# A change to a kernel

A Trainium2 kernel in raw Bass. Each change is traced through the code before it is run; then its result is given, and at the end why.

## The inputs

From the reference program:

~~~python
kernel_name = 'mk_gps_d1_gnn_r8_bff6d9'
~~~

The reference program's inputs, by name, type and shape:

~~~text
x: float32 [384, 1024]
src: int32 [12288]
dst: int32 [12288]
edge_type_5: int32 [12288]
L0_gnn_edge_type_weights: float32 [4]
L0_gnn_wq: float32 [1024, 1024]
L0_gnn_bq: float32 [1024]
L0_gnn_wk: float32 [1024, 1024]
L0_gnn_bk: float32 [1024]
L0_gnn_wv: float32 [1024, 1024]
L0_gnn_bv: float32 [1024]
L0_gnn_wiq: float32 [1024, 1024]
L0_gnn_biq: float32 [1024]
L0_gnn_wik: float32 [1024, 1024]
L0_gnn_bik: float32 [1024]
L0_gnn_wiv: float32 [1024, 1024]
L0_gnn_biv: float32 [1024]
L0_gnn_wo: float32 [1024, 1024]
L0_gnn_bo: float32 [1024]
L0_mix_Wq: float32 [1024, 1024]
L0_mix_bq: float32 [1024]
L0_mix_Wk: float32 [1024, 1024]
L0_mix_bk: float32 [1024]
L0_mix_Wv: float32 [1024, 1024]
L0_mix_bv: float32 [1024]
L0_mix_Wo: float32 [1024, 1024]
L0_mix_bo: float32 [1024]
L0_ffn_base_W: float32 [1024, 1024]
L0_ffn_base_b: float32 [1024]
L0_ffn_disc_mu: float32 [8, 1024]
L0_ffn_disc_sigma: float32 [8, 1024]
L0_ffn_down_W: float32 [8, 1024, 64]
L0_ffn_down_b: float32 [8, 64]
L0_ffn_up_W: float32 [8, 64, 1024]
L0_ffn_up_b: float32 [8, 1024]
L0_ffn_conv_W: float32 [8, 1024, 1024]
L0_ffn_conv_b: float32 [8, 1024]
~~~

## The kernel

This version passes the check below. Parts that the changes do not touch are left out, as marked.

~~~python
from contextlib import ExitStack
import concourse.bass as bass
from concourse import mybir
F32 = mybir.dt.float32
F32R = mybir.dt.float32r
I32 = mybir.dt.int32
U32 = mybir.dt.uint32
ALU = mybir.AluOpType
ACT = mybir.ActivationFunctionType
X = mybir.AxisListType.X
ds = bass.ds
P = 128
N = 384
D = 1024
NT = N // P
KB = D // P
HD = 64
HALF = 512
E = 12288
CH = E // P
CJ = 3
STEPS = CH // CJ
STREAMS = 4
DEEP = CH // STREAMS
DEAD = 262144.0
EXPERTS = 8
R = 64
EPS = 1e-5
SCALE = 1.0 / HD ** 0.5
ABSENT = -1e30
SLOTS = 3
A_BASE = [4 * m for m in range(4)]
JOBS = 40
def slot_use(r):
    return r % SLOTS, (16, 16, 0)[r % SLOTS] + r // SLOTS
V2_JOBS = ((0, 1, 2, 3), (5, 6, 7, 8))
K2_FIRST = 4
def pair_jobs(j):
    first = 9 + 4 * j
    return first, first + (j < KB - 1), first + 1 + (j < KB - 1), first + 2 + (j < KB - 1)
TAIL = [slot_use(JOBS + b) for b in range(32)]
E_AT = [16, 17, 18, 19, 20, 21, 22, 26]
V_AT = [23, 24, 25, 27, 28, 29, 30, 31]
DVE_SPLITS = (25, 28, 30, 31)
C_USES, E_USES, V_USES = TAIL[:16], [TAIL[i] for i in E_AT], [TAIL[i] for i in V_AT]
SCORE_BANKS = ((2, 3, 4), (5, 6, 2))
TURN_BANKS = ((2, 3, 4), (5, 6, 2))
V2_BANKS = ((2, 3, 4), (5, 6, 7))
C_BANKS = ((3, 4, 1), (0, 5, 2))
E_BANKS = ((4, 5, 3), (0, 1, 2))
LN_BANKS = (6, 0, 2)
C_ID, C_TRI, C_ONES, C_EIDX, C_ONE, C_ALL = 0, 128, 256, 384, 392, 520
def gps_layer(nc, x, out, weights, conv, down, upT, up_b, down_b, conv_b, disc, bias_cols,
              rows, edge_weights, edge_rows, edge_cols, consts):
    with ExitStack() as ctx:
        def sb(name, shape, dt):
            return ctx.enter_context(nc.sbuf_tensor(name, shape, dt))
        def sem(name):
            return ctx.enter_context(nc.semaphore(name))
        key_dram = nc.dram_tensor("key_dram", [CH, P], F32, kind="Internal").ap()
        tables = [nc.dram_tensor(f"table{g}", [N * N, 1], F32, kind="Internal").ap() for g in range(STREAMS)]
        raw = [sb(f"raw{s}", [P, D], F32) for s in range(SLOTS)]
        w_hi = [sb(f"w_hi{s}", [P, D], F32R) for s in range(SLOTS)]
        w_lo = [sb(f"w_lo{s}", [P, D], F32R) for s in range(SLOTS)]
        xT = [sb(f"xT_{c}", [P, KB, N], F32R) for c in ("hi", "lo")]
# ... lines 66 to 71 left out
        U = sb("U", [P, 6 * D], F32)
        x_rows = U[:, 0:NT * D].rearrange("p (t d) -> p t d", t=NT)
        xn_rows = U[:, NT * D:2 * NT * D].rearrange("p (t d) -> p t d", t=NT)
# ... lines 75 to 89 left out
        cst = sb("cst", [P, C_ALL], F32)
# ... lines 91 to 95 left out
        bias = sb("bias", [P, 9 * KB], F32)
# ... lines 97 to 110 left out
        stats = sb("stats", [P, NT, 2, 6], F32)
        mv = sb("mv", [P, NT, 2], F32)
        rstd = sb("rstd", [P, 4, NT], F32)
# ... lines 114 to 118 left out
        PS = ctx.enter_context(nc.psum_tensor("PS", [P, 8, HALF], F32))
# ... lines 120 to 146 left out
        cst_in = sem("cst_in")
        const_in = sem("const_in")
        ew_in = sem("ew_in")
        edges_in = sem("edges_in")
        x_in = [sem(f"x_in{t}") for t in range(NT)]
        key_out = sem("key_out")
        key_calc = sem("key_calc")
        key_in = [sem(f"key_in{s}") for s in range(2)]
        prep = sem("prep")
        aprep = sem("aprep")
        norm_step = sem("norm_step")
        var_ready = sem("var_ready")
        rstd_guess = sem("rstd_guess")
        rstd_ready = sem("rstd_ready")
        xn_ready = sem("xn_ready")
        xn_mid = sem("xn_mid")
        xt_turned = sem("xt_turned")
        xt_hi = sem("xt_hi")
        xt_done = sem("xt_done")
        evac_hi = sem("evac_hi")
        bank_free = [sem(f"bank_free{s}") for s in range(2)]
        dup_ready = sem("dup_ready")
        where_ready = sem("where_ready")
        blanked = sem("blanked")
        blank_ready = sem("blank_ready")
# ... lines 172 to 212 left out
        x2_turned = sem("x2_turned")
# ... lines 214 to 234 left out
        y_done = sem("y_done")
        y_ready = sem("y_ready")
        stored = sem("stored")
        block = ctx.enter_context(nc.Block())
        @block.sync
        def _(sp):
            def load_weights(slot, use, src):
                sp.wait_ge(lo_ready[slot], use + 1)
                sp.dma_start(raw[slot][:], src).then_inc(w_in[slot], 16)
            for t in range(NT):
                sp.dma_start(x_rows[:, t, :], x[t * P:(t + 1) * P, :]).then_inc(x_in[t], 16)
            for m in range(4):
                with sp.Fori(0, KB // 2) as i:
                    for s in range(2):
                        load_weights(s, A_BASE[m] + i, weights[ds(i * 2 + (8 * m + s), 1)]
                                     .rearrange("a p n -> (a p) n"))
                    for s in range(2):
                        sp.wait_ge(key_out, 16)
                        sp.wait_ge(xt_done, NT)
                        sp.wait_ge(where_ready, i * 2 + (8 * m + s + 1))
                        sp.dma_start(key_row[:, s, :],
                                     key_dram[ds(i * 2 * CJ + CJ * (8 * m + s), CJ), :]
                                     .rearrange("c e -> (c e)").partition_broadcast(P)
                                     ).then_inc(key_in[s], 16)
            for r in range(JOBS):
                load_weights(*slot_use(r), weights[32 + r])
            for b, (s, use) in enumerate(C_USES + E_USES[:7]):
                load_weights(s, use, weights[72 + b])
            sp.wait_ge(idx_ready, 1)
            expert = sp.value_load(pick_i[0:1, 0:1], min_val=0, max_val=EXPERTS - 1)
            sp.dma_start(raw_down, down[ds(expert, 1)].rearrange("a p k r -> (a p) k r")).then_inc(small_in, 16)
            sp.dma_start(raw_up, upT[ds(expert, 1)].rearrange("a p k r -> (a p) k r")).then_inc(small_in, 16)
            sp.dma_start(raw_upb, up_b[ds(expert, 1)].rearrange("a p k -> (a p) k")).then_inc(small_in, 16)
            sp.dma_start(raw_downb[0:R, :], down_b[ds(expert, 1)].rearrange("a r o -> (a r) o")).then_inc(small_in, 16)
            for b, (s, use) in enumerate(V_USES):
                if b == 3:
                    sp.dma_start(conv_row, conv_b[ds(expert, 1)].rearrange("a d -> (a d)").partition_broadcast(P)
                                 ).then_inc(convb_in, 16)
                    load_weights(*E_USES[7], weights[72 + 23])
                load_weights(s, use, conv[ds(expert * 8 + b, 1)].rearrange("a p n -> (a p) n"))
            for half in range(2):
                c = slice(half * HALF, (half + 1) * HALF)
                for t in range(NT):
                    sp.wait_ge(y_ready, half * NT + t + 1)
                    sp.dma_start(out[t * P:(t + 1) * P, c], x_rows[:, t, c]).then_inc(stored, 16)
            sp.wait_ge(stored, 16 * 2 * NT)
        @block.gpsimd
        def _(pool):
            def split_lo(slot, use):
                pool.wait_ge(hi_ready[slot], use + 1)
                pool.tensor_tensor(w_lo[slot][:], raw[slot][:], w_hi[slot][:].bitcast(F32),
                                   ALU.subtract).then_inc(lo_ready[slot], 1)
            given = [(lo_ready[s], 1) for s in range(SLOTS)] + [(w_used[s], 1) for s in range(SLOTS)] + [
                (where_ready, 2), (bank_free[0], 1), (bank_free[1], 1), (score_read, 1),
                (mixv_ready, 1), (mix_ready, 1), (o_summed, 1)]
            for n, (s, k) in enumerate(given):
                pool.memset(tiny[:, n:n + 1], 0.0).then_inc(s, k)
            pool.memset(Q2[:, 0:2 * NT, :], ABSENT).then_inc(blanked, 1)
            pool.wait_ge(key_calc, 1)
            pool.dma_start(key_dram, erow[:, 0:P]).then_inc(key_out, 16)
            pool.wait_ge(blank_ready, 3)
            for g in range(STREAMS):
                pool.dma_start(tables[g].rearrange("(t p n) o -> p t (n o)", t=NT, p=P),
                               blank[1 if g else 0]).then_inc(scattered[g], 16)
            for k in range(CH):
                pool.wait_ge(where_ready, k // CJ + 3)
                pool.wait_ge(scattered[k % STREAMS], 16 * (k // STREAMS + 1))
                pool.indirect_dma_start(
                    tables[k % STREAMS], bass.IndirectOffsetOnAxis(ap=where[:, k:k + 1], axis=0),
                    evalue[:, k:k + 1], None, bounds_check=N * N - 1,
                    oob_is_err=False).then_inc(scattered[k % STREAMS], 16)
            for g, into in enumerate([mask[:]] + later):
                pool.wait_ge(scattered[g], 16 * (DEEP + 1))
                pool.dma_start(into, tables[g].rearrange("(t p n) o -> p t (n o)", t=NT, p=P)).then_inc(mask_in, 16)
            pool.wait_ge(ql_ready, KB)
            pool.dma_start(row_bo, rows.partition_broadcast(P)).then_inc(rows_in, 16)
            pool.wait_ge(ol_ready, KB)
            pool.wait_ge(ml_ready, KB)
            pool.dma_start(x_rows, x.rearrange("(t p) d -> p t d", p=P)).then_inc(xr_in, 16)
            for b in range(2, 32):
                if b not in DVE_SPLITS:
                    split_lo(*TAIL[b])
        @block.scalar
        def _(act):
            def split_hi(slot, use):
                act.wait_ge(w_in[slot], use * 16 + 16)
                act.wait_ge(w_used[slot], use + 1)
                act.activation(w_hi[slot][:], raw[slot][:], ACT.Copy).then_inc(hi_ready[slot], 1)
            def guess_rstd(n):
                t = n % NT
                act.wait_ge(var_ready, n + 1)
                act.activation(rstd[:, 1, t:t + 1], rstd[:, 0, t:t + 1], ACT.Sqrt).then_inc(rstd_guess, 1)
            def norm_rows(which, done):
                guess_rstd(NT * which)
                if which:
                    split_hi(*E_USES[1])
                guess_rstd(NT * which + 1)
                act.wait_ge(rstd_ready, NT * which + 2)
                act.activation(xn_rows[:, 1, :], x_rows[:, 1, :], ACT.Identity, scale=rstd[:, 2, 1:2],
                               bias=rstd[:, 3, 1:2]).then_inc(done, 1)
                guess_rstd(NT * which + 2)
            def turned(t):
                b = LN_BANKS[t]
                return PS[:, b:b + 2, :].rearrange("p b (k n) -> p (b k) n", k=4), slice(t * P, (t + 1) * P)
            act.dma_start(ew[:], edge_weights.partition_broadcast(P)).then_inc(ew_in, 16)
            act.dma_start(cst[:], consts).then_inc(cst_in, 16)
            act.dma_start(erow_i, edge_rows).then_inc(edges_in, 16)
            act.dma_start(ecol_i, edge_cols).then_inc(edges_in, 16)
            act.dma_start(bias[:], bias_cols).then_inc(const_in, 16)
            act.dma_start(disc_in[:], disc).then_inc(const_in, 16)
            norm_rows(0, xn_mid)
            split_hi(0, 0)
            for t in range(NT):
                act.wait_ge(xt_turned, t + 1)
                src, r = turned(t)
                act.activation(xT[0][:, :, r], src, ACT.Copy).then_inc(xt_hi, 1)
            act.wait_ge(prep, 3)
            act.activation(ew_t[:, 0:4], ew_t[:, 0:4], ACT.Exp).then_inc(aprep, 1)
            act.wait_ge(aprep, 1)
            act.activation(ew_t[:, 0:4], ew_t[:, 0:4], ACT.Ln, bias=1.0).then_inc(aprep, 1)
            act.wait_ge(const_in, 32)
            for m in range(4):
                dst = [T0, T1, T2, Q2][m]
                if m == 3:
                    for g in range(STREAMS):
                        act.wait_ge(scattered[g], 16)
                with act.Fori(0, KB // 2) as i:
                    for s in range(2):
                        split_hi(1 - s, A_BASE[m] + i + s)
                        act.wait_ge(w_used[s], A_BASE[m] + i + 2)
                        plain = m == 3
                        act.activation((dst if plain else dst[0])[:, ds(i * 2 + s, 1), :]
                                       .rearrange("p a n -> p (a n)"), PS[:, s, 0:N], ACT.Identity,
                                       bias=bias[:, ds(i * 2 + (8 * m + s), 1)]
                                       ).then_inc(bank_free[s] if plain else evac_hi, 1)
                if m == 0:
                    act.wait_ge(cst_in, 16)
                    act.activation(head_ones[:], cst[:, C_ONES:C_ONES + P], ACT.Copy).then_inc(aprep, 1)
            def v2_out(half):
                slot, use = slot_use(V2_JOBS[half][3])
                act.wait_ge(w_used[slot], use + 2)
                for t in range(NT):
                    act.activation(v2_rows[:, t, half * HALF:(half + 1) * HALF], PS[:, V2_BANKS[half][t], :],
                                   ACT.Copy).then_inc(v_copied, 1)
            def k2_hi(j, r):
                slot, use = slot_use(r)
                act.wait_ge(w_used[slot], use + 2)
                act.activation(k_part[0], PS[:, 0, 0:N], ACT.Identity,
                               bias=bias[:, 4 * KB + j:4 * KB + j + 1]).then_inc(kh_ready, 1)
            def q2_hi(j):
                act.activation(q_part[0][:], Q2[:, j, :], ACT.Copy).then_inc(qh_ready, 1)
            for r in range(9):
                split_hi(*slot_use(r + 1))
# ... lines 388 to 396 left out
            def pair(j):
# ... lines 398 to 400 left out
                def turned_hi(h):
                    for t in range(NT):
                        act.wait_ge(prob_turned, j * 6 + (3 * h + t + 1))
                        act.activation(probT[0][:, t, :], PS[:, TURN_BANKS[h][t], 0:N], ACT.Copy).then_inc(pT_hi, 1)
                def exps(h):
                    act.wait_ge(nmax_ready, j * 2 + (h + 1))
                    for t in range(NT):
                        act.activation(prob[:, h, t, :], prob[:, h, t, :], ACT.Exp, bias=nmax[:, h, t:t + 1],
                                       scale=SCALE, accum_out=ssum[:, h, t:t + 1]).then_inc(exp_done, 1)
                def square(dst, bank, n, r):
                    slot, use = slot_use(r)
                    act.wait_ge(w_used[slot], use + 2)
                    act.activation(dst, PS[:, bank, 0:N], ACT.Square,
                                   bias=bias[:, n * KB + j:n * KB + j + 1]).then_inc(sq_done, 1)
# ... lines 415 to 440 left out
                act.wait_ge(sq_summed, j + 1)
                act.activation(sq_q, sq_q, ACT.Exp, scale=-0.5).then_inc(feat_exp, 1)
                act.wait_ge(feat_exp, j + 1)
                act.activation(feat[0], sq_q, ACT.Copy).then_inc(feat_hi, 1)
                split_hi(*ahead[3])
                slot, use = slot_use(rv)
# ... lines 447 to 449 left out
                act.activation(mix_v, PS[:, 1, 0:N], ACT.Identity,
                               bias=bias[:, 8 * KB + j:8 * KB + j + 1]).then_inc(mixv_ready, 1)
            def pv_copy(j, h):
                act.wait_ge(pv_done, j * 2 + (h + 1))
                rows_in_psum = slice(64 * (1 - h), 64 * (1 - h) + 64)
                act.activation(pv_low[64 * h:64 * h + 64, :], PS[rows_in_psum, 7, 0:N],
                               ACT.Copy).then_inc(pv_copied, 1)
            def mix_hi(j):
                act.wait_ge(mix_ready, j + 2)
                act.activation(T2[0][:, j, :], mix_v, ACT.Copy).then_inc(mh_ready, 1)
            def out_hi(j):
                act.wait_ge(o_summed, j * 2 + 3)
                act.activation(T0[0][:, j, :], attn_o, ACT.Copy).then_inc(oh_ready, 1)
            for j in range(KB):
                pair(j)
            pv_copy(KB - 1, 1)
            mix_hi(KB - 1)
            out_hi(KB - 1)
            for b in range(2, 17):
                split_hi(*TAIL[b])
            norm_rows(1, x2n_mid)
            for t in range(NT):
                act.wait_ge(x2_turned, t + 1)
                src, r = turned(t)
                act.activation(xT[0][:, :, r], src, ACT.Copy).then_inc(x2_hi, 1)
            for t in range(NT):
                act.wait_ge(x2_done, t + 1)
                src, r = turned(t)
                act.activation(xn_T[:, :, r], src, ACT.Copy).then_inc(x2_copied, 1)
            for b in range(18, 30):
                split_hi(*TAIL[b])
            act.wait_ge(hdown_done, 1)
            act.activation(h_low[0:R, :], PS[R:2 * R, 7, 0:N], ACT.Copy).then_inc(hlow_ready, 1)
            act.wait_ge(h_step, 2)
            act.activation(hT[0][0:R, :], h_sum[0:R, :], ACT.Copy).then_inc(hT_hi, 1)
            split_hi(*TAIL[30])
            act.wait_ge(w_used[V_USES[3][0]], V_USES[3][1] + 2)
            act.activation(pc[0][:, 0:HALF], PS[:, 6, :], ACT.Copy).then_inc(pc_hi, 1)
            split_hi(*TAIL[31])
            act.wait_ge(w_used[V_USES[7][0]], V_USES[7][1] + 2)
            act.activation(pc[0][:, HALF:D], PS[:, 7, :], ACT.Copy).then_inc(pc_hi, 1)
        @block.vector
        def _(dve):
            normed = [0]
            def step(ins):
                normed[0] += 1
                ins.then_inc(norm_step, 1)
                dve.wait_ge(norm_step, normed[0])
            def row_stats(which, t):
                for c in range(2):
                    dve.bn_stats(stats[:, t, c, :], x_rows[:, t, c * HALF:(c + 1) * HALF]).then_inc(norm_step, 1)
                normed[0] += 2
                dve.wait_ge(norm_step, normed[0])
                step(dve.bn_aggr(mv[:, t, :], stats[:, t, :, :].rearrange("p c s -> p (c s)")))
                dve.tensor_scalar(rstd[:, 0, t:t + 1], mv[:, t, 1:2], EPS, None, ALU.add).then_inc(var_ready, 1)
            def row_norm(which, t, done):
                v, y, z, m = (rstd[:, c, t:t + 1] for c in range(4))
                dve.wait_ge(rstd_guess, NT * which + t + 1)
                step(dve.reciprocal(y, y))
                step(dve.tensor_tensor(z, y, y, ALU.mult))
                step(dve.tensor_tensor(z, z, v, ALU.mult))
                step(dve.tensor_scalar(z, z, -0.5, 1.5, ALU.mult, ALU.add))
                step(dve.tensor_tensor(z, z, y, ALU.mult))
                dve.scalar_tensor_tensor(out=m, in0=mv[:, t, 0:1], scalar=-1.0, in1=z,
                                         op0=ALU.mult, op1=ALU.mult).then_inc(rstd_ready, 1)
                if t != 1:
                    dve.tensor_scalar(xn_rows[:, t, :], x_rows[:, t, :], mv[:, t, 0:1], z,
                                      ALU.subtract, ALU.mult).then_inc(done, 1)
            def turned(t):
                b = LN_BANKS[t]
                return PS[:, b:b + 2, :].rearrange("p b (k n) -> p (b k) n", k=4), slice(t * P, (t + 1) * P)
            dve.wait_ge(x_in[0], 16)
            row_stats(0, 0)
            dve.wait_ge(x_in[1], 16)
            row_stats(0, 1)
            row_norm(0, 0, xn_ready)
            row_norm(0, 1, xn_ready)
            dve.wait_ge(x_in[2], 16)
            row_stats(0, 2)
            row_norm(0, 2, xn_ready)
            dve.wait_ge(ew_in, 16)
            dve.tensor_scalar(ew_t[:, 0:4], ew[:], -1.0, None, ALU.mult).then_inc(prep, 1)
            dve.wait_ge(prep, 1)
            dve.tensor_tensor(ew_t[:, 0:4], ew_t[:, 0:4], ew[:], ALU.min).then_inc(prep, 1)
            dve.tensor_scalar(ew_t[:, 4:8], ew[:], 0.0, None, ALU.max).then_inc(prep, 1)
            def split_weights(slot, use):
                dve.wait_ge(hi_ready[slot], use + 1)
                dve.tensor_tensor(w_lo[slot][:], raw[slot][:], w_hi[slot][:].bitcast(F32),
                                  ALU.subtract).then_inc(lo_ready[slot], 1)
            dve.wait_ge(edges_in, 32)
            dve.tensor_copy(erow, erow_i).then_inc(prep, 1)
            dve.tensor_copy(ecol[:], ecol_i).then_inc(prep, 1)
            dve.wait_ge(prep, 5)
            dve.scalar_tensor_tensor(out=erow[:, 0:P], in0=erow[:, 0:P], scalar=float(N), in1=erow[:, P:2 * P],
                                     op0=ALU.mult, op1=ALU.add).then_inc(key_calc, 1)
            for t in range(NT):
                dve.wait_ge(xt_hi, t + 1)
                src, r = turned(t)
                dve.tensor_tensor(xT[1][:, :, r], src, xT[0][:, :, r].bitcast(F32),
                                  ALU.subtract).then_inc(xt_done, 1)
            split_weights(0, 0)
            dve.wait_ge(aprep, 2)
            dve.tensor_tensor(ew[:], ew_t[:, 0:4], ew_t[:, 4:8], ALU.add).then_inc(prep, 1)
            dve.wait_ge(prep, 6)
            dve.tensor_scalar(ew[:], ew[:], 1.0 / SCALE, None, ALU.mult).then_inc(prep, 1)
            src_c, dst_c, type_c = (ecol[:, c * CH:(c + 1) * CH] for c in range(3))
            dve.scalar_tensor_tensor(out=ekey[:], in0=src_c, scalar=float(N), in1=dst_c,
                                     op0=ALU.mult, op1=ALU.add).then_inc(prep, 1)
            dve.wait_ge(prep, 7)
            dve.wait_ge(cst_in, 16)
            dve.tensor_scalar(diag_w, ident, ew[:, 3:4], None, ALU.mult).then_inc(prep, 1)
            dve.wait_ge(prep, 9)
            dve.wait_ge(blanked, 1)
            for t in range(NT):
                dve.copy_predicated(blank[0][:, t, t * P:(t + 1) * P], ident.bitcast(U32),
                                    diag_w).then_inc(blank_ready, 1)
            for w in range(3):
                dve.tensor_scalar(typed[w], type_c, float(w + 1), ew[:, w:w + 1], ALU.is_equal,
                                  ALU.mult).then_inc(prep, 1)
            dve.tensor_scalar(typed[3], type_c, 4.0, ew[:, 3:4], ALU.is_ge, ALU.mult).then_inc(prep, 1)
            dve.tensor_scalar(typed[4], type_c, 0.0, ew[:, 3:4], ALU.is_le, ALU.mult).then_inc(prep, 1)
            for w in range(1, 5):
                dve.wait_ge(prep, 13 + w)
                dve.tensor_tensor(typed[0], typed[0], typed[w], ALU.add).then_inc(prep, 1)
            dve.wait_ge(prep, 18)
            def two_jobs(m, i):
                dst = [T0, T1, T2, None][m]
                splits_before = 8 * m
                for s in range(2):
# ... lines 579 to 590 left out
                    dve.scalar_tensor_tensor(out=where[:, these], in0=dup[:, these], scalar=DEAD,
                                             in1=ekey[:, these], op0=ALU.mult,
                                             op1=ALU.add).then_inc(where_ready, 1)
                    split_weights(1 - s, A_BASE[m] + i + s)
                    if dst:
# ... lines 596 to 602 left out
            def merge_table(g):
                dve.wait_ge(mask_in, 16 * STREAMS)
                dve.tensor_scalar(present, later[g], ABSENT, None, ALU.not_equal).then_inc(mask_step, 1)
                dve.wait_ge(mask_step, 2 * g + 1)
                dve.copy_predicated(mask[:].rearrange("p t n -> p (t n)"),
                                    present.bitcast(U32).rearrange("p t n -> p (t n)"),
                                    later[g].rearrange("p t n -> p (t n)")).then_inc(mask_step, 1)
                dve.wait_ge(mask_step, 2 * g + 2)
# ... lines 611 to 624 left out
            def k2_lo(j):
                dve.wait_ge(kh_ready, j + 1)
                dve.scalar_tensor_tensor(out=k_part[1], in0=PS[:, 0, 0:N],
                                         scalar=bias[:, 4 * KB + j:4 * KB + j + 1], in1=k_part[0].bitcast(F32),
                                         op0=ALU.add, op1=ALU.subtract).then_inc(kl_ready, 1)
            def q2_lo(j):
                dve.wait_ge(qh_ready, j + 1)
                dve.tensor_tensor(q_part[1][:], Q2[:, j, :], q_part[0][:].bitcast(F32),
                                  ALU.subtract).then_inc(ql_ready, 1)
# ... lines 634 to 641 left out
            def pv_sum(j, h):
                r = slice(64 * h, 64 * h + 64)
                dve.wait_ge(pv_copied, j * 2 + (h + 1))
                dve.scalar_tensor_tensor(out=attn_o[r, :], in0=PS[r, 7, 0:N],
                                         scalar=bias[r, 5 * KB + j:5 * KB + j + 1], in1=pv_low[r, :],
                                         op0=ALU.add, op1=ALU.add).then_inc(o_summed, 1)
            def mix_lo(j):
                dve.wait_ge(mh_ready, j + 1)
                dve.tensor_tensor(T2[1][:, j, :], mix_v, T2[0][:, j, :].bitcast(F32),
                                  ALU.subtract).then_inc(ml_ready, 1)
            def out_lo(j):
                dve.wait_ge(oh_ready, j + 1)
                dve.tensor_tensor(T0[1][:, j, :], attn_o, T0[0][:, j, :].bitcast(F32),
                                  ALU.subtract).then_inc(ol_ready, 1)
            def pair(j):
# ... lines 657 to 667 left out
                def normalise(h):
                    dve.wait_ge(exp_done, j * 6 + (3 * h + 3))
                    dve.reciprocal(rsum[:, h, :], ssum[:, h, :]).then_inc(recip_done, 1)
                    dve.wait_ge(recip_done, j * 2 + (h + 1))
                    for t in range(NT):
                        dve.tensor_scalar(prob[:, h, t, :], prob[:, h, t, :], rsum[:, h, t:t + 1], None,
                                          ALU.mult).then_inc(prob_ready, 1)
                def turned_lo(h):
                    for t in range(NT):
                        dve.wait_ge(pT_hi, j * 6 + (3 * h + t + 1))
                        dve.tensor_tensor(probT[1][:, t, :], PS[:, TURN_BANKS[h][t], 0:N],
                                          probT[0][:, t, :].bitcast(F32), ALU.subtract).then_inc(pT_ready, 1)
# ... lines 680 to 704 left out
                dve.wait_ge(feat_hi, j + 1)
                dve.tensor_tensor(feat[1], sq_q, feat[0].bitcast(F32), ALU.subtract).then_inc(feat_ready, 1)
                split_weights(*ahead[3])
                dve.wait_ge(coeff_done, j + 1)
                dve.wait_ge(mixv_ready, j + 2)
                dve.tensor_tensor(mix_v, PS[:, 0, 0:N], mix_v, ALU.mult).then_inc(mix_ready, 1)
            for j in range(KB):
                pair(j)
# ... lines 713 to 717 left out
            for r in range(2):
                if r:
                    dve.wait_ge(res_ready, NT)
                for t in range(NT):
                    dve.tensor_tensor(x_rows[:, t, :], x_rows[:, t, :], row_bo[:, r, :], ALU.add).then_inc(res_ready, 1)
            dve.wait_ge(res_ready, 2 * NT)
            def add_sums(half, t):
                c = slice(half * HALF, (half + 1) * HALF)
                if t < NT - 1:
                    dve.wait_ge(c_done, half * (NT - 1) + t + 1)
                else:
                    slot, use = C_USES[8 * half + 7]
                    dve.wait_ge(w_used[slot], use + 2)
                dve.tensor_tensor(x_rows[:, t, c], PS[:, C_BANKS[half][t], :], x_rows[:, t, c],
                                  ALU.add).then_inc(x2_ready, 1)
            for t in range(NT):
                add_sums(0, t)
# ... lines 735 to 738 left out
                if t == 0:
                    row_norm(1, 0, x2n_ready)
            add_sums(1, 2)
            row_norm(1, 1, x2n_ready)
            dve.wait_ge(x2_ready, 2 * NT)
            row_stats(1, 2)
            row_norm(1, 2, x2n_ready)
            for t in range(NT):
                dve.wait_ge(x2_hi, t + 1)
                src, r = turned(t)
                dve.tensor_tensor(xT[1][:, :, r], src, xT[0][:, :, r].bitcast(F32),
                                  ALU.subtract).then_inc(x2_done, 1)
            dve.memset(t0l[:, 0:2 * D].bitcast(F32), 0.0).then_inc(aug_zero, 1)
            dve.memset(hT[0][R:P, :].bitcast(F32), 0.0)
            dve.memset(hT[1][R:P, :].bitcast(F32), 0.0).then_inc(aug_zero, 1)
            dve.wait_ge(aug_zero, 2)
            dve.memset(hT[0][R:R + 1, :].bitcast(F32), 1.0).then_inc(aug_zero, 1)
            dve.wait_ge(x2_copied, NT)
            dve.tensor_reduce(moments[:, 0, :], xn_T, X, ALU.add).then_inc(moment_done, 1)
            for k in range(KB):
                if k:
# ... lines 760 to 763 left out
            def lstep(ins):
                ls[0] += 1
                ins.then_inc(loss_step, 1)
                dve.wait_ge(loss_step, ls[0])
# ... lines 768 to 785 left out
            for t in range(NT):
                dve.tensor_tensor(x_rows[:, t, :], x_rows[:, t, :], row_bo[:, 2, :], ALU.add).then_inc(res_ready, 1)
            dve.wait_ge(small_in, 64)
            dve.tensor_copy(wd[:, :, 0:R], raw_down).then_inc(down_hi, 1)
            dve.tensor_copy(aug[0][:, :, 0:R], raw_up).then_inc(aug_hi, 1)
            dve.tensor_copy(aug[0][:, :, R:R + 1], raw_upb.unsqueeze(2)).then_inc(aug_hi, 1)
            dve.wait_ge(down_hi, 1)
            dve.tensor_tensor(wd[:, :, R:P], raw_down, wd[:, :, 0:R].bitcast(F32), ALU.subtract).then_inc(down_ready, 1)
            dve.wait_ge(aug_hi, 2)
            dve.tensor_tensor(aug[1][:, :, 0:R], raw_up, aug[0][:, :, 0:R].bitcast(F32), ALU.subtract).then_inc(aug_ready, 1)
            dve.tensor_tensor(aug[1][:, :, R:R + 1], raw_upb.unsqueeze(2), aug[0][:, :, R:R + 1].bitcast(F32),
                              ALU.subtract).then_inc(aug_ready, 1)
            def split_lo(b):
                s, use = TAIL[b]
                dve.wait_ge(hi_ready[s], use + 1)
                dve.tensor_tensor(w_lo[s][:], raw[s][:], w_hi[s][:].bitcast(F32),
                                  ALU.subtract).then_inc(lo_ready[s], 1)
            split_lo(25)
            dve.wait_ge(convb_in, 16)
            dve.wait_ge(res_ready, 3 * NT)
            for t in range(NT):
                dve.tensor_tensor(x_rows[:, t, :], x_rows[:, t, :], conv_row, ALU.add).then_inc(res_ready, 1)
            def split_p(half):
                c = slice(half * HALF, (half + 1) * HALF)
                dve.wait_ge(pc_hi, half + 1)
                dve.tensor_tensor(pc[1][:, c], PS[:, 6 + half, :], pc[0][:, c].bitcast(F32), ALU.subtract).then_inc(pc_ready, 1)
            split_lo(28)
            dve.wait_ge(hlow_ready, 1)
            dve.tensor_tensor(h_sum[0:R, :], PS[0:R, 7, 0:N], h_low[0:R, :], ALU.add).then_inc(h_step, 1)
            dve.wait_ge(h_step, 1)
            dve.tensor_scalar(h_sum[0:R, :], h_sum[0:R, :], raw_downb[0:R, :], 0.0, ALU.add, ALU.max).then_inc(h_step, 1)
            dve.wait_ge(hT_hi, 1)
            dve.tensor_tensor(hT[1][0:R, :], h_sum[0:R, :], hT[0][0:R, :].bitcast(F32), ALU.subtract).then_inc(hT_ready, 1)
            split_lo(30)
            split_p(0)
            split_lo(31)
            def final_rows(half):
                c = slice(half * HALF, (half + 1) * HALF)
                for t in range(NT):
                    dve.wait_ge(y_done, half * NT + t + 1)
                    dve.tensor_tensor(x_rows[:, t, c], PS[:, E_BANKS[half][t], :], x_rows[:, t, c],
                                      ALU.add).then_inc(y_ready, 1)
            dve.wait_ge(res_ready, 4 * NT)
            final_rows(0)
            split_p(1)
            final_rows(1)
        @block.tensor
        def _(pe):
            def turn(t, turned):
                for k in range(KB):
                    last = pe.transpose(PS[:, LN_BANKS[t] + k // 4, (k % 4) * P:(k % 4 + 1) * P],
                                        xn_rows[:, t, k * P:(k + 1) * P], ident)
                last.then_inc(turned, 1)
            def column_job(slot, use, src, bank):
                o = PS[:, bank, 0:N]
                pe.wait_ge(hi_ready[slot], use + 1)
                for k in range(KB):
                    wh = w_hi[slot][:, k * P:(k + 1) * P]
                    pe.matmul(o, wh, src[0][:, k, :], start=(k == 0), stop=False)
                    pe.matmul(o, wh, src[1][:, k, :], start=False, stop=False)
                pe.wait_ge(lo_ready[slot], use + 2)
                for k in range(KB):
                    wl = w_lo[slot][:, k * P:(k + 1) * P]
                    last = pe.matmul(o, wl, src[0][:, k, :], start=False, stop=(k == KB - 1))
                last.then_inc(w_used[slot], 1)
            def rows_of(bank, src, weights_in, part, slot, kp, k2, t, start, stop):
                return pe.matmul(bank, src[part][:, 2 * kp + k2, t * P:(t + 1) * P],
                                 weights_in[slot][:, k2 * HALF:(k2 + 1) * HALF], start=start, stop=stop)
            def row_block(slot, use, src, banks, kp, first, final=False):
                pe.wait_ge(hi_ready[slot], use + 1)
                for part in range(2):
                    for k2 in range(2):
                        for t in range(NT):
                            rows_of(banks[t], src, w_hi, part, slot, kp, k2, t,
                                    first and part == 0 and k2 == 0, False)
                pe.wait_ge(lo_ready[slot], use + 2)
                for k2 in range(2):
                    for t in range(NT):
                        last = rows_of(banks[t], src, w_lo, 0, slot, kp, k2, t, False, final and k2 == 1)
                last.then_inc(w_used[slot], 1)
            def row_tile(bank, src, t, kp, slots, first, final):
                lasts = []
                for n, slot in enumerate(slots):
                    for k2 in range(2):
                        for part in range(2):
                            rows_of(bank, src, w_hi, part, slot, kp + n, k2, t,
                                    first and n == 0 and k2 == 0 and part == 0, False)
                    for k2 in range(2):
                        last = rows_of(bank, src, w_lo, 0, slot, kp + n, k2, t, False,
                                       final and n == 1 and k2 == 1)
                    lasts.append(last)
                return lasts
            def split_ready(slots_and_uses):
                for slot, use in slots_and_uses:
                    pe.wait_ge(hi_ready[slot], use + 1)
                    pe.wait_ge(lo_ready[slot], use + 2)
            pe.wait_ge(cst_in, 16)
            pe.wait_ge(xn_ready, 1)
            turn(0, xt_turned)
            pe.wait_ge(xn_mid, 1)
            turn(1, xt_turned)
            pe.wait_ge(xn_ready, 2)
            turn(2, xt_turned)
            pe.wait_ge(xt_done, NT)
            for m in range(4):
                src = [xT, xT, xT, T0][m]
                with pe.Fori(0, KB // 2) as i:
                    for s in range(2):
                        pe.wait_ge(bank_free[s], i + (A_BASE[m] + 1))
                        column_job(s, A_BASE[m] + i, src, s)
            for half in range(2):
                for kp in range(4):
                    row_block(*slot_use(V2_JOBS[half][kp]), T2, [PS[:, b, :] for b in V2_BANKS[half]], kp,
                              kp == 0, kp == 3)
                if half == 0:
                    for s in range(2):
                        pe.wait_ge(bank_free[s], 1 + 16)
                    column_job(*slot_use(K2_FIRST), T1, 0)
            def scores(j):
                pe.wait_ge(ql_ready, j + 1)
                pe.wait_ge(kl_ready, j + 1)
                for t in range(NT):
# ... lines 908 to 911 left out
                    for n, (qc, kc) in enumerate(((0, 0), (1, 0), (0, 1))):
                        for h in range(2):
# ... lines 914 to 916 left out
                            if n == 2:
                                last.then_inc(score_done, 1)
            def turn_probs(j, h):
                pe.wait_ge(prob_ready, j * 6 + (3 * h + 3))
                for m in range(NT):
                    for t in range(NT):
                        last = pe.transpose(PS[:, TURN_BANKS[h][m], t * P:(t + 1) * P],
                                            prob[:, h, t, m * P:(m + 1) * P], ident)
                    last.then_inc(prob_turned, 1)
            def pv(j, h):
                pe.wait_ge(pT_ready, j * 6 + (3 * h + 3))
                pe.wait_ge(o_summed, j * 2 + (h + 1))
                for m in range(NT):
                    for part in range(2):
                        last = pe.matmul(PS[:, 7, 0:N], vs[:, m, h, :], probT[part][:, m, :],
                                         start=(m == 0 and part == 0), stop=(m == NT - 1 and part == 1))
                last.then_inc(pv_done, 1)
            def coefficients(j):
                pe.wait_ge(feat_hi, j + 1)
                pe.matmul(PS[:, 0, 0:N], head_ones[:], feat[0], start=True, stop=False)
                pe.wait_ge(feat_ready, j + 1)
                pe.matmul(PS[:, 0, 0:N], head_ones[:], feat[1], start=False, stop=True).then_inc(coeff_done, 1)
# ... lines 939 to 973 left out
            for half in range(2):
                banks = [PS[:, b, :] for b in C_BANKS[half]]
                uses = C_USES[8 * half:8 * half + 8]
                for b in range(half == 0, 6):
                    pe.wait_ge(ol_ready if b >= 4 else ml_ready, 2 * (b % 4) + 2)
                    row_block(*uses[b], T2 if b < 4 else T0, banks, b % 4, b == 0)
                split_ready(uses[6:8])
                pe.wait_ge(ol_ready, KB)
                slots = (uses[6][0], uses[7][0])
                for t in range(NT):
                    lasts = row_tile(banks[t], T0, t, 2, slots, False, True)
                    if t < NT - 1:
                        lasts[1].then_inc(c_done, 1)
                for slot, last in zip(slots, lasts):
                    last.then_inc(w_used[slot], 1)
            pe.wait_ge(x2n_ready, 1)
            turn(0, x2_turned)
            pe.wait_ge(x2n_mid, 1)
            turn(1, x2_turned)
            pe.wait_ge(x2n_ready, 2)
            turn(2, x2_turned)
            split_ready(E_USES[0:2])
            slots = (E_USES[0][0], E_USES[1][0])
            for t in range(NT):
                pe.wait_ge(x2_done, t + 1)
                if t == NT - 1:
                    pe.wait_ge(x2_copied, NT)
                lasts = row_tile(PS[:, E_BANKS[0][t], :], xT, t, 0, slots, True, False)
            for slot, last in zip(slots, lasts):
                last.then_inc(w_used[slot], 1)
            for b in (2, 3):
                row_block(*E_USES[b], xT, [PS[:, n, :] for n in E_BANKS[0]], b, False)
            pe.wait_ge(loss_step, 7)
            pe.matmul(PS[:, 7, 0:EXPERTS], ones_f32, loss[:, 0, :], start=True, stop=True).then_inc(loss_sum, 1)
            for b in range(3):
                row_block(*E_USES[4 + b], xT, [PS[:, n, :] for n in E_BANKS[1]], b, b == 0)
            def y_sums(half):
                c = slice(half * HALF, (half + 1) * HALF)
                pe.wait_ge(pc_ready, half + 1)
                for t in range(NT):
                    r = slice(t * P, (t + 1) * P)
                    o = PS[:, E_BANKS[half][t], :]
                    pe.matmul(o, hT[0][:, r], pc[0][:, c], start=False, stop=False)
                    pe.matmul(o, hT[1][:, r], pc[0][:, c], start=False, stop=False)
                    pe.matmul(o, hT[0][:, r], pc[1][:, c], start=False, stop=True).then_inc(y_done, 1)
            def x_down():
                pe.wait_ge(down_ready, 1)
                for k in range(KB):
                    for part in range(2):
                        last = pe.matmul(PS[:, 7, 0:N], wd[:, k, :], xT[part][:, k, :],
                                         start=(k == 0 and part == 0), stop=(k == KB - 1 and part == 1))
                last.then_inc(hdown_done, 1)
            pe.wait_ge(aug_ready, 2)
            for b, (s, use) in enumerate(V_USES):
# ... lines 1028 to 1049 left out
def columns(w):
    return w.reshape(KB, P, KB, P).transpose(2, 1, 0, 3).reshape(KB, P, D)
def halves(w):
    return w.reshape(4, 2, P, 2, HALF).transpose(3, 0, 2, 1, 4).reshape(8, P, D)
def kernel(**inputs):
# ... lines 1055 to 1073 left out
    consts = np.zeros((P, C_ALL), np.float32)
# ... lines 1075 to 1098 left out
    args = {k: nc.dram_tensor(k, v.shape, mybir.dt.from_np(v.dtype), kind="ExternalInput").ap()
            for k, v in arrays.items()}
    out = nc.dram_tensor("out", (N, D), F32, kind="ExternalOutput").ap()
# ... lines 1102 to 1105 left out
~~~

## The check

Each version is built for the chip and then run in the instruction-level simulator with its race detector on. The run must end, and the outputs must be finite and agree with the reference within bounds. A version can fail by a data race, a semaphore race, a deadlock, NaN or inf, wrong values, a read of memory that it has not written, or a refusal by the build. The simulator fills memory that was never written with NaN and refuses most reads of bytes that still belong to an earlier tile.

## Change 1, to the kernel above

~~~diff
--- before.py
+++ after.py
@@ -29,6 +29,7 @@
 SCALE = 1.0 / HD ** 0.5
 ABSENT = -1e30
 SLOTS = 3
+WARM = 40
 A_BASE = [4 * m for m in range(4)]
 JOBS = 40
 def slot_use(r):
@@ -155,6 +156,8 @@
         prep = sem("prep")
         aprep = sem("aprep")
         norm_step = sem("norm_step")
+        warm_ready = sem("warm_ready")
+        id_in = sem("id_in")
         var_ready = sem("var_ready")
         rstd_guess = sem("rstd_guess")
         rstd_ready = sem("rstd_ready")
@@ -241,7 +244,7 @@
             def load_weights(slot, use, src):
                 sp.wait_ge(lo_ready[slot], use + 1)
                 sp.dma_start(raw[slot][:], src).then_inc(w_in[slot], 16)
-            for t in range(NT):
+            for t in (0, 2):
                 sp.dma_start(x_rows[:, t, :], x[t * P:(t + 1) * P, :]).then_inc(x_in[t], 16)
             for m in range(4):
                 with sp.Fori(0, KB // 2) as i:
@@ -322,7 +325,7 @@
                 act.activation(w_hi[slot][:], raw[slot][:], ACT.Copy).then_inc(hi_ready[slot], 1)
             def guess_rstd(n):
                 t = n % NT
-                act.wait_ge(var_ready, n + 1)
+                act.wait_ge(var_ready, t + 1)
                 act.activation(rstd[:, 1, t:t + 1], rstd[:, 0, t:t + 1], ACT.Sqrt).then_inc(rstd_guess, 1)
             def norm_rows(which, done):
                 guess_rstd(NT * which)
@@ -336,18 +339,25 @@
             def turned(t):
                 b = LN_BANKS[t]
                 return PS[:, b:b + 2, :].rearrange("p b (k n) -> p (b k) n", k=4), slice(t * P, (t + 1) * P)
+            act.dma_start(x_rows[:, 1, :], x[P:2 * P, :]).then_inc(x_in[1], 16)
+            act.dma_start(cst[:, 0:C_TRI], consts[:, 0:C_TRI]).then_inc(id_in, 16)
+            act.wait_ge(x_in[0], 16)
             act.dma_start(ew[:], edge_weights.partition_broadcast(P)).then_inc(ew_in, 16)
-            act.dma_start(cst[:], consts).then_inc(cst_in, 16)
+            act.dma_start(cst[:, C_TRI:C_ALL], consts[:, C_TRI:C_ALL]).then_inc(cst_in, 16)
             act.dma_start(erow_i, edge_rows).then_inc(edges_in, 16)
             act.dma_start(ecol_i, edge_cols).then_inc(edges_in, 16)
             act.dma_start(bias[:], bias_cols).then_inc(const_in, 16)
             act.dma_start(disc_in[:], disc).then_inc(const_in, 16)
-            norm_rows(0, xn_mid)
             split_hi(0, 0)
-            for t in range(NT):
-                act.wait_ge(xt_turned, t + 1)
-                src, r = turned(t)
-                act.activation(xT[0][:, :, r], src, ACT.Copy).then_inc(xt_hi, 1)
+            act.wait_ge(rstd_ready, NT)
+            act.activation(xn_rows[:, 1, :], x_rows[:, 1, :], ACT.Identity, scale=rstd[:, 2, 1:2],
+                           bias=rstd[:, 3, 1:2]).then_inc(xn_mid, 1)
+            for t, k in ((0, 0), (1, 0), (2, 0), (2, 1)):
+                if k == 0:
+                    act.wait_ge(xt_turned, t + 1)
+                banks, r = turned(t)
+                ks = slice(4 * k, 4 * k + 4 if t == 2 else KB)
+                act.activation(xT[0][:, ks, r], banks[:, ks, :], ACT.Copy).then_inc(xt_hi, 1)
             act.wait_ge(prep, 3)
             act.activation(ew_t[:, 0:4], ew_t[:, 0:4], ACT.Exp).then_inc(aprep, 1)
             act.wait_ge(aprep, 1)
@@ -504,7 +514,7 @@
                 dve.tensor_scalar(rstd[:, 0, t:t + 1], mv[:, t, 1:2], EPS, None, ALU.add).then_inc(var_ready, 1)
             def row_norm(which, t, done):
                 v, y, z, m = (rstd[:, c, t:t + 1] for c in range(4))
-                dve.wait_ge(rstd_guess, NT * which + t + 1)
+                dve.wait_ge(rstd_guess, t + 1)
                 step(dve.reciprocal(y, y))
                 step(dve.tensor_tensor(z, y, y, ALU.mult))
                 step(dve.tensor_tensor(z, z, v, ALU.mult))
@@ -518,15 +528,29 @@
             def turned(t):
                 b = LN_BANKS[t]
                 return PS[:, b:b + 2, :].rearrange("p b (k n) -> p (b k) n", k=4), slice(t * P, (t + 1) * P)
-            dve.wait_ge(x_in[0], 16)
-            row_stats(0, 0)
-            dve.wait_ge(x_in[1], 16)
-            row_stats(0, 1)
-            row_norm(0, 0, xn_ready)
-            row_norm(0, 1, xn_ready)
-            dve.wait_ge(x_in[2], 16)
-            row_stats(0, 2)
-            row_norm(0, 2, xn_ready)
+            dve.memset(w_lo[2][:, 0:P + HALF].bitcast(F32), 0.0).then_inc(warm_ready, 1)
+            for t in range(NT):
+                dve.wait_ge(x_in[t], 16)
+                for c in range(2):
+                    dve.bn_stats(stats[:, t, c, :], x_rows[:, t, c * HALF:(c + 1) * HALF]).then_inc(norm_step, 1)
+                normed[0] += 2
+            for t in range(NT):
+                dve.wait_ge(norm_step, 2 * t + 2)
+                dve.bn_aggr(mv[:, t, :], stats[:, t, :, :].rearrange("p c s -> p (c s)")).then_inc(norm_step, 1)
+            normed[0] += NT
+            dve.wait_ge(norm_step, normed[0])
+            mean3, var3 = mv[:, :, 0], mv[:, :, 1]
+            step(dve.tensor_scalar(rstd[:, 0, :], var3, EPS, None, ALU.add))
+            step(dve.tensor_scalar(rstd[:, 1, :], rstd[:, 0, :], -0.5, None, ALU.mult))
+            step(dve.tensor_tensor(rstd[:, 2, :], rstd[:, 1, :], rstd[:, 1, :], ALU.mult))
+            step(dve.tensor_tensor(rstd[:, 2, :], rstd[:, 2, :], rstd[:, 0, :], ALU.mult))
+            step(dve.tensor_scalar(rstd[:, 2, :], rstd[:, 2, :], -0.5, 1.5, ALU.mult, ALU.add))
+            step(dve.tensor_tensor(rstd[:, 2, :], rstd[:, 2, :], rstd[:, 1, :], ALU.mult))
+            dve.scalar_tensor_tensor(out=rstd[:, 3, :], in0=mean3, scalar=-1.0, in1=rstd[:, 2, :],
+                                     op0=ALU.mult, op1=ALU.mult).then_inc(rstd_ready, NT)
+            for t in (0, 2):
+                dve.tensor_scalar(xn_rows[:, t, :], x_rows[:, t, :], mv[:, t, 0:1], rstd[:, 2, t:t + 1],
+                                  ALU.subtract, ALU.mult).then_inc(xn_ready, 1)
             dve.wait_ge(ew_in, 16)
             dve.tensor_scalar(ew_t[:, 0:4], ew[:], -1.0, None, ALU.mult).then_inc(prep, 1)
             dve.wait_ge(prep, 1)
@@ -543,7 +567,7 @@
             dve.scalar_tensor_tensor(out=erow[:, 0:P], in0=erow[:, 0:P], scalar=float(N), in1=erow[:, P:2 * P],
                                      op0=ALU.mult, op1=ALU.add).then_inc(key_calc, 1)
             for t in range(NT):
-                dve.wait_ge(xt_hi, t + 1)
+                dve.wait_ge(xt_hi, t + 1 if t < 2 else NT + 1)
                 src, r = turned(t)
                 dve.tensor_tensor(xT[1][:, :, r], src, xT[0][:, :, r].bitcast(F32),
                                   ALU.subtract).then_inc(xt_done, 1)
@@ -556,6 +580,7 @@
             dve.scalar_tensor_tensor(out=ekey[:], in0=src_c, scalar=float(N), in1=dst_c,
                                      op0=ALU.mult, op1=ALU.add).then_inc(prep, 1)
             dve.wait_ge(prep, 7)
+            dve.wait_ge(id_in, 16)
             dve.wait_ge(cst_in, 16)
             dve.tensor_scalar(diag_w, ident, ew[:, 3:4], None, ALU.mult).then_inc(prep, 1)
             dve.wait_ge(prep, 9)
@@ -836,13 +861,15 @@
                     last = pe.transpose(PS[:, LN_BANKS[t] + k // 4, (k % 4) * P:(k % 4 + 1) * P],
                                         xn_rows[:, t, k * P:(k + 1) * P], ident)
                 last.then_inc(turned, 1)
-            def column_job(slot, use, src, bank):
+            def column_job(slot, use, src, bank, low=None):
                 o = PS[:, bank, 0:N]
                 pe.wait_ge(hi_ready[slot], use + 1)
-                for k in range(KB):
-                    wh = w_hi[slot][:, k * P:(k + 1) * P]
-                    pe.matmul(o, wh, src[0][:, k, :], start=(k == 0), stop=False)
-                    pe.matmul(o, wh, src[1][:, k, :], start=False, stop=False)
+                for part in range(2):
+                    if part and low:
+                        pe.wait_ge(*low)
+                    for k in range(KB):
+                        pe.matmul(o, w_hi[slot][:, k * P:(k + 1) * P], src[part][:, k, :],
+                                  start=(k == 0 and part == 0), stop=False)
                 pe.wait_ge(lo_ready[slot], use + 2)
                 for k in range(KB):
                     wl = w_lo[slot][:, k * P:(k + 1) * P]
@@ -879,20 +906,24 @@
                 for slot, use in slots_and_uses:
                     pe.wait_ge(hi_ready[slot], use + 1)
                     pe.wait_ge(lo_ready[slot], use + 2)
-            pe.wait_ge(cst_in, 16)
+            pe.wait_ge(warm_ready, 1)
+            for n in range(WARM):
+                pe.matmul(PS[:, 4, :], w_lo[2][:, 0:P], w_lo[2][:, P:P + HALF], start=True, stop=True)
+            pe.wait_ge(id_in, 16)
             pe.wait_ge(xn_ready, 1)
             turn(0, xt_turned)
             pe.wait_ge(xn_mid, 1)
             turn(1, xt_turned)
             pe.wait_ge(xn_ready, 2)
             turn(2, xt_turned)
-            pe.wait_ge(xt_done, NT)
+            pe.wait_ge(cst_in, 16)
+            pe.wait_ge(xt_hi, NT + 1)
             for m in range(4):
                 src = [xT, xT, xT, T0][m]
                 with pe.Fori(0, KB // 2) as i:
                     for s in range(2):
                         pe.wait_ge(bank_free[s], i + (A_BASE[m] + 1))
-                        column_job(s, A_BASE[m] + i, src, s)
+                        column_job(s, A_BASE[m] + i, src, s, (xt_done, NT) if m == 0 else None)
             for half in range(2):
                 for kp in range(4):
                     row_block(*slot_use(V2_JOBS[half][kp]), T2, [PS[:, b, :] for b in V2_BANKS[half]], kp,
~~~

### Trace

1. The hunks, in order.
- `WARM = 40`; new semaphores `warm_ready` and `id_in`.
- Sync: only x tiles 0 and 2 are loaded there.
- `guess_rstd` now waits `var_ready` >= t+1, and `row_norm` waits `rstd_guess` >= t+1.
- Scalar: x tile 1 load, `cst` split into 0:128 (`id_in`) and 128:520 (`cst_in`), `split_hi(0, 0)` moved up, one `xn_mid` activation, four `xt_hi` copies.
- Vector: memset of `w_lo[2][:, 0:640]`, batched statistics and a new rstd computation on `mv` and `rstd`.
- Vector: low parts wait `xt_hi` >= 1, 2, 4; an added `id_in` wait.
- Tensor: `column_job` runs all high products first, with an optional wait `low` between them and the low-part products.
- Tensor: 40 warm matmuls into bank 4. Before the column jobs, `xt_done` >= 3 is replaced by `xt_hi` >= 4, and `xt_done` moves into `low` when m is 0.

2. Loads. Vector waits each of `x_in[0..2]` at 16; sync feeds 0 and 2, scalar feeds 1. Each semaphore has one DMA of 16. Scalar's `act.wait_ge(x_in[0], 16)` depends on sync's first, unconditional DMA. No cycle.

3. `cst`. `ident` starts at `C_ID` 0 and is 128 wide, so `id_in` covers it. PE waits `id_in` before `turn` and `cst_in` before the jobs. Vector waits both before `diag_w`. Scalar's `head_ones` copy reads 256:384, covered by `cst_in`. These close.

4. Warm matmuls. Operands are `w_lo[2]` columns 0:128 and 128:640; the memset writes exactly 640 columns and `warm_ready` orders it. The output is 512 fp32, one bank, with `start=True`. The turned tiles use banks 6-7, 0-1 and 2-3, so bank 4 is free. Who next writes `w_lo[2]`? Its first use is r = 2; its high split on scalar comes after the Fori loops, which wait `w_used[s]` increments made by PE jobs issued after the warm matmuls. The Trainium skill page on TensorE says MATMULs complete in program order, so the later low split behind `hi_ready[2]` is ordered. Closed.

5. Vector counts. `bn_stats` brings `norm_step` to 2, 4, 6. The three `bn_aggr` wait 2, 4, 6 and raise it to 9; `normed` is 6 + 3 = 9. The six `step` calls go to 15. All increments come from Vector, whose queue is strict FIFO. `row_stats(1, ...)` later continues from 15. `rstd_ready` becomes 3 by one increment; layer 1 waits 3 + 2 = 5 as its second statistic arrives. `xn_ready` becomes 2 in layer 0, and PE waits 1 and 2.

6. Old guess semaphores. Layer 0 no longer increments `var_ready` or `rstd_guess`. In layer 1, n = 3, 4, 5 gives t = 0, 1, 2, so waits of 1, 2, 3 match increments of 1, 2, 3. No hang.

7. The arithmetic of the new rstd. With v = var + EPS in row 0, row 1 is `rstd[:, 0, :], -0.5, None, ALU.mult`, which is y = -0.5v. Row 2 is then (1.5 - 0.5·y²·v)·y. For v = 1: y² = 0.25, the factor is 1.375, and the result is -0.6875, where the inverse root is 1. For v = 0.5 the factor is 1.484 and the result about -0.371, where 1.414 is needed. No reciprocal or root remains in this block, so row 2 is not the reciprocal deviation. The normalised rows are finite but wrong. The old code obtained y by Sqrt and reciprocal. This is a value fault that every schedule meets, visible only when outputs are compared.

8. Scalar order. `split_hi(0, 0)` needs `w_in[0]` >= 16 and `w_used[0]` >= 1. Sync's load needs `lo_ready[0]` >= 1. Both starting counts come from pool memsets that wait for nothing. The `xn_mid` activation follows `rstd_ready` >= 3, and x tile 1 was complete before Vector's statistics. PE then turns tile 1. No cycle.

9. The high copies. The list (0,0), (1,0), (2,0), (2,1) gives `xt_hi` 1, 2, 3, 4. For t = 0 and 1, `ks` is 0:8. For t = 2 it is 0:4, then 4:8. Vector's waits of 1, 2, 4 match, so each low subtraction reads a finished high part. PE's wait of 4 covers all of `xT[0]`.

10. What does PE overwrite after that weaker wait? The first job is `column_job(0, 0, xT, 0, (xt_done, 3))`, whose output is `PS[:, 0, 0:384]`. With `LN_BANKS = (6, 0, 2)`, tile 1 was transposed into banks 0 and 1. Two readers use it: scalar's copy, which raises `xt_hi` to 2, and Vector's `dve.tensor_tensor(xT[1][:, :, r], src, xT[0]...)` at t = 1, which raises `xt_done` to 2. Is the second reader ordered before PE's first write?

11. PE's waits before that write, listed: `warm_ready` 1, `id_in` 16, `xn_ready` 1, `xn_mid` 1, `xn_ready` 2, `cst_in` 16, `xt_hi` 4, `bank_free[0]` 1, `hi_ready[0]` 1. The value `bank_free[0]` = 1 is the starting increment from pool's memset. `xt_hi` and `hi_ready[0]` are incremented by scalar, which waits for no low subtraction beforehand. `xn_ready` is incremented by Vector before the subtractions. None carries the completion of Vector's tile 1 read.

12. The `low` wait sits after the part-0 loop. Eight matmuls, the first with `start=True` at k = 0, have already written bank 0 by then. `lo_ready[0]` is later still. In the old code `pe.wait_ge(xt_done, NT)` ordered all three reads before any job; that wait was both the readiness of `xT[1]` and the release of bank 0, and the second role is now lost.

13. Can it overlap in practice? Vector must first pass `ew_in` and `edges_in` 32, do the edge copies, then subtract 1024 columns of tile 0 and 1024 of tile 1. Scalar needs only one tile 0 copy, one tile 1 copy and two half copies to reach 4. Vector may well be in, or before, tile 1 when PE starts. The Trainium skill page on PSUM also says a TensorE write and a VectorE read of one bank and quadrant together raise a collision; here they also touch the same bytes.

14. Other banks. Bank 1 is written by the s = 1 job, issued after the first job's `xt_done` >= 3, so it is safe. Banks 2, 3, 6 and 7 are not targets of the column jobs. `xT[1]` is read only after `xt_done` 3. For m = 3 the source is T0, with no `low`; its producers lie in partly left-out lines, so no finding there.

15. Weighing. Two faults stand. The bank 0 write against Vector's tile 1 read has no ordering path at all, arises near the start of the run, and falls to the race detector. The wrong rstd is certain but appears only in the final comparison. The forecast is a data race on PSUM bank 0 first, with wrong values behind it.

Verdict before the run: it fails with a data race (chance of passing: 2 in 100).

### Result

The version failed with a data race.

~~~text
PsumBankConflict: PSUM bank conflict (core 0): PE WRITE(PS) and the earlier DVE READ(PS) both use PSUM bank 0, partitions 0-31, and nothing orders them: the earlier instruction is DVE instruction #27 and engine PE is only synchronized with DVE instructions through #19.
Prior Instruction I-1974 : DVE TensorTensor wait:S[xt_hi]>=2 out=[dt.float32r@xT_lo_set+128:[[3072, 128], [384, 8], [1, 128]]] in=[dt.float32@PS_set:[[4096, 128], [1, 1024]], dt.float32@xT_hi_set+128:[[3072, 128], [384, 8], [1, 128]]] op=AluOpType.subtract  update:S[xt_done]++1
Current Instruction I-3575 :  PE Matmult wait:S[hi_ready0]>=R[PE_tmp_3571] out=[dt.float32@PS_set:[[4096, 128], [1, 384]]] in=[dt.float32r@xT_hi_set:[[3072, 128], [1, 384]], dt.float32r@w_hi0_set:[[1024, 128], [1, 128]]] start_tensor_calc=True stop_tensor_calc=False tile_size=(128, 128) tile_position=(0, 0) 
~~~

## Trying a fix

Steps 11 and 12 found it: DVE #27 reads bank 0 and raises `xt_done` to 2; PE's matmul I-3575 is synchronized only through #19. Bank 0 needs that second count before the jobs. Step 7's wrong rstd also needs its inverse root, from `Sqrt` and reciprocal.

~~~diff
--- before.py
+++ after.py
@@ -326,5 +326,5 @@
             def guess_rstd(n):
                 t = n % NT
-                act.wait_ge(var_ready, t + 1)
+                act.wait_ge(var_ready, n + 1)
                 act.activation(rstd[:, 1, t:t + 1], rstd[:, 0, t:t + 1], ACT.Sqrt).then_inc(rstd_guess, 1)
             def norm_rows(which, done):
@@ -350,4 +350,6 @@
             act.dma_start(disc_in[:], disc).then_inc(const_in, 16)
             split_hi(0, 0)
+            act.wait_ge(var_ready, NT)
+            act.activation(rstd[:, 1, :], rstd[:, 0, :], ACT.Sqrt).then_inc(rstd_guess, NT)
             act.wait_ge(rstd_ready, NT)
             act.activation(xn_rows[:, 1, :], x_rows[:, 1, :], ACT.Identity, scale=rstd[:, 2, 1:2],
@@ -515,5 +517,5 @@
             def row_norm(which, t, done):
                 v, y, z, m = (rstd[:, c, t:t + 1] for c in range(4))
-                dve.wait_ge(rstd_guess, t + 1)
+                dve.wait_ge(rstd_guess, NT * which + t + 1)
                 step(dve.reciprocal(y, y))
                 step(dve.tensor_tensor(z, y, y, ALU.mult))
@@ -541,6 +543,7 @@
             dve.wait_ge(norm_step, normed[0])
             mean3, var3 = mv[:, :, 0], mv[:, :, 1]
-            step(dve.tensor_scalar(rstd[:, 0, :], var3, EPS, None, ALU.add))
-            step(dve.tensor_scalar(rstd[:, 1, :], rstd[:, 0, :], -0.5, None, ALU.mult))
+            dve.tensor_scalar(rstd[:, 0, :], var3, EPS, None, ALU.add).then_inc(var_ready, NT)
+            dve.wait_ge(rstd_guess, NT)
+            step(dve.reciprocal(rstd[:, 1, :], rstd[:, 1, :]))
             step(dve.tensor_tensor(rstd[:, 2, :], rstd[:, 1, :], rstd[:, 1, :], ALU.mult))
             step(dve.tensor_tensor(rstd[:, 2, :], rstd[:, 2, :], rstd[:, 0, :], ALU.mult))
@@ -919,4 +922,5 @@
             pe.wait_ge(cst_in, 16)
             pe.wait_ge(xt_hi, NT + 1)
+            pe.wait_ge(xt_done, 2)
             for m in range(4):
                 src = [xT, xT, xT, T0][m]
~~~

`xt_done` >= 2 orders Vector's tile 1 read before PE writes bank 0, while tile 2's low part may still overlap the high products. The batched root feeds the existing Newton step. Both guess semaphores start layer 1 at 3, so its restored waits are 4, 5, 6. `norm_step` ends layer 0 at 14, matching `normed`. No new wait closes a cycle. The remaining risk is a hidden overlap in left-out lines. Chance of passing: 88 in 100.

The patched version passed the check.

The pass confirms the patched version as a whole, which was not run on a chip. The patch cures the bank 0 fault by order. It gives up the overlap of tile 1's low subtraction with the first high products. The statistics stay on Vector, but the reciprocal deviation no longer comes from Vector alone, since its root is taken on Scalar. Separate layer 0 banks for tile 1, such as 4 and 5, are another place to mend. Neither the wait nor the root change was tested alone.

## Why change 1 failed

The rule, from the message, is that accesses by two engines to one PSUM bank and partitions need an order. Before the change, `xt_done` >= 3 supplied it for all three tiles.

A chip could be harmed: PE could overwrite unread values, and the Trainium skill's PSUM page says simultaneous access raises `PSUM_COLLISION` with wrong reads. Not run there.

The trace in hindsight. The forecast was right. Steps 10 to 12 decided it and hold: they name bank 0, tile 1's Vector read, and every PE wait before the first write.

The result settles step 13's doubt only as far as ordering; how often a chip would overlap the two was not measured.

Step 7's arithmetic recounts, but the failing run stopped before it could show. The patched version takes the root by `ACT.Sqrt` over `rstd[:, 0, :]` and Vector's `reciprocal`, so the pass does not tell what the product with -0.5 would have done in the comparison. Step 14 leaves the producers of T0 open on left-out lines; the pass raised nothing there.

To carry over. When a wait on a second reader's semaphore is moved later or replaced by the first reader's, check whether it also released a PSUM bank that another engine writes next, and list each remaining wait before that first write.
